# Two adapter-augmented linear layers with soft top-k routed low-rank output

A Trainium2 kernel in raw Bass, and a series of changes to it. Each change is traced through the code, then its result is given.

The kernel runs eight batches, in four pairs, through two linear layers with low-rank adapters and adds a low-rank term weighted by a soft top-k router. Most fp32 matmul operands are split into a high part, copied by the Scalar engine, and a low remainder, subtracted by the Vector engine or GpSimd, so that PE can sum three products in PSUM. The weights of `W0` land in a two-slot ring, are transposed into `w_t` in two halves, and are split into `w_hi` and `w_lo`, which hold two batches each. PE's `layer_a` produces a batch in `bank[b % 2]`; the Scalar engine saves it, PE turns it, and the split result feeds `low0` and the next layer. The engines run separate instruction streams, and counting semaphores such as `w_hi_done`, `w_lo0_done`, `c0_saved` and `c0t_lo_done` order every hand-over between them.

## The inputs

The reference program's inputs, by name, type and shape:

~~~text
x: float32 [8, 128, 512]
itok_B_3_7: int32 [8]
itok_B_1_7: int32 [8]
L0_cond_weight: float32 [8, 512, 512]
L0_ffn_weight: float32 [512, 512]
L0_ffn_bias: float32 [512]
L0_ffn_lora_A: float32 [3, 16, 512]
L0_ffn_lora_B: float32 [3, 512, 16]
L0_ffn_lora_start_indices: int32 [4]
L1_cond_weight: float32 [512, 512]
L1_cond_bias: float32 [512]
L1_cond_lora_a_weights: float32 [8, 16, 512]
L1_cond_lora_b_weights: float32 [8, 512, 16]
L1_cond_scaling_factors: float32 [8]
L1_ffn_W: float32 [512, 512]
L1_ffn_b: float32 [512]
L1_ffn_A: float32 [512, 32]
L1_ffn_Bmat: float32 [32, 512]
L1_ffn_LiMEs: float32 [8, 32]
~~~

## The kernel

This version passes the check below. Parts that the changes do not touch are left out, as marked.

~~~python
from contextlib import ExitStack
import concourse.bass as bass
from concourse import mybir
F32 = mybir.dt.float32
F32R = mybir.dt.float32r
I32 = mybir.dt.int32
ALU = mybir.AluOpType
ACT = mybir.ActivationFunctionType
AX = mybir.AxisListType
P = 128
Q = 32
EPS = 1e-6
GAMMA = 0.5
SOFT_TOPK_TEMP = 0.5
ALPHA = 16.0
def build(nc, x, id0, id1, W0, W1, bias1, A0, B0, starts, W2, b2, a1, B1, s1, W3, b3, A, Bmat, L, out):
    NB, S, D = x.shape
    NW = W0.shape[0]
    C = D // P
    TB = D // Q
    NL0, R0, _ = A0.shape
    NL1, R1, _ = a1.shape
    K0 = NL0 * R0
    K1 = NL1 * R1
    R = A.shape[1]
    NE = L.shape[0]
    NS = R + 2 * NE
    NP = NB // 2
    SCALING = ALPHA / R
    assert S == P and K1 == P and 2 * K0 <= P and D == 512 and 4 * R == P and NB % 2 == 0
    ctx = ExitStack()
    with ctx, nc.allow_non_contiguous_dma(reason="three vectors of a few hundred values"):
        def sb(name, shape, dt=F32):
            return ctx.enter_context(nc.sbuf_tensor(name, shape, dt))
        def sem(name):
            return ctx.enter_context(nc.semaphore(name))
        RING = 2
        w_in = sb("w_in", [P, RING, C * D])
        w_t = sb("w_t", [P, C * D])
        w_hi = sb("w_hi", [P, 2, C, D], F32R)
        w_lo = sb("w_lo", [P, 2, C, D], F32R)
        w1_hi = sb("w1_hi", [P, C, D], F32R)
        w1_lo = sb("w1_lo", [P, C, D], F32R)
# ... lines 44 to 53 left out
        with nc.sbuf_tensor("early", [P, (NP - 1) * 2 * C * 2 * S], F32) as early:
# ... lines 55 to 57 left out
        x1_lo = [x1_parts[:, i, 1] for i in range(NP - 1)]
        x1_hi.append(w_hi[:, 0, :, 0:2 * S])
        x1_lo.append(w_lo[:, 0, :, 0:2 * S])
        low0_hi = sb("low0_hi", [2 * K0, 2 * S], F32R)
        low0_lo = sb("low0_lo", [2 * K0, 2 * S], F32R)
# ... lines 63 to 114 left out
        def early_part(n):
            used[0] += n
            return early[:, used[0] - n:used[0]]
# ... lines 118 to 135 left out
        w_tok = x_in[0:NB * NE, NB * (NS + R):NB * (NS + R) + S]
        zs = w_t[:, 0:NB * P].rearrange("p (b g r) -> p b g r", b=NB, g=4)
        z_parts = c0_hi[:, 0].rearrange("p c s -> p (c s)").rearrange("p (b s) -> p b s", b=NB)
        out_sb = w_in[:, 1].rearrange("p (n d) -> p n d", d=D)
        bank = [ctx.enter_context(nc.psum_tensor(f"bank{n}", [P, D], F32)) for n in range(8)]
# ... lines 141 to 153 left out
        b1_hi_done, b1_lo_done = sem("b1_hi_done"), sem("b1_lo_done")
        w_turned, w_hi_done, w_lo0_done = sem("w_turned"), sem("w_hi_done"), sem("w_lo0_done")
        w1_turned, w1_hi_done, w1_lo_done = sem("w1_turned"), sem("w1_hi_done"), sem("w1_lo_done")
        w_lo1_done, w2_lo_pool = sem("w_lo1_done"), sem("w2_lo_pool")
        b2_hi_done, b2_lo_done = sem("b2_hi_done"), sem("b2_lo_done")
        x_turned, x_hi_done, x_lo_done = sem("x_turned"), sem("x_hi_done"), sem("x_lo_done")
# ... lines 160 to 184 left out
        out_ready, out_done = sem("out_ready"), sem("out_done")
        def halves(ap, h):
            return ap.rearrange("p (t c q) -> p c t q", c=C, q=Q)[:, :, TB // 2 * h:TB // 2 * (h + 1), :]
        def rows(ap, h):
            return ap[:, :, D // 2 * h:D // 2 * (h + 1)].rearrange("p c (t q) -> p c t q", q=Q)
        def chunk(ap, c):
            return ap[:, P * c:P * (c + 1)]
        def tok(ap, b):
            return ap[..., S * (b % 2):S * (b % 2 + 1)]
        def columns(step):
            return slice(0, D) if step < NB - 1 else slice(D // 2 * (step - NB + 1), D // 2 * (step - NB + 2))
        def f32(ap):
            return ap.bitcast(F32)
        def by_adapter(ap):
            return ap.rearrange("p c (n r) -> p c n r", n=NL1)
        def w1_in(e):
            return w1_t.rearrange("p (e m c q) -> p e c m q", e=4, m=C, c=C)[:, e]
        def w1_out(ap, e):
            return ap[:].rearrange("p c (m e q) -> p e c m q", e=4, m=C)[:, e]
        def w2_in(c):
            return w_in[:, w_slot("w2")[0], D * c:D * (c + 1)].rearrange("p (e m q) -> p m e q", e=4, m=C)
        def w2_out(ap, c):
            return ap[:, 1, c].rearrange("p (m e q) -> p m e q", e=4, m=C)
        order = ["w3", "w2", 0, 1, "w1"] + list(range(2, NB))
        def w_slot(b):
            n = order.index(b)
            return n % RING, 64 * (n // RING)
# ... lines 212 to 214 left out
        def _(sp):
            def load(name, dst, src):
                sp.dma_start(dst, src).then_inc(ld[name], 16)
                loads[name] = loads.get(name, 0) + 16
            def load_x(i):
                if i >= 1:
                    sp.wait_ge(x_turned, i)
                src = x[2 * i:2 * i + 2].rearrange("b (t q) (a j) -> a q (b t) j", q=Q, a=4)
                for a in range(4):
                    dst = x_in[Q * a:Q * (a + 1), :].rearrange("q (n j) -> q n j", j=P)
                    sp.dma_start(dst, src[a]).then_inc(x_landed, 16)
            def load_w(b):
# ... lines 227 to 253 left out
                if b == "w1":
                    src = W1.rearrange("(t q) (a j) -> a q t j", q=Q, a=4)
                else:
                    src = W0[bass.ds(w, 1)].rearrange("w (t q) (a j) -> a q (w t) j", q=Q, a=4)
                for a in range(4):
# ... lines 259 to 289 left out
            for n in range(4):
                sp.wait_ge(out_stored[n], 32 if n < 3 else 48)
        @block.gpsimd
        def _(pool):
            nc.gpsimd.memset(ident[:], 0.0).then_inc(ident_zero, 1)
            pool.wait_ge(ident_zero, 1)
            nc.gpsimd.affine_select(out=ident[:], in_=ident[:], compare_op=ALU.not_equal, fill=1.0, base=0,
                                    pattern=[[-1, P]], channel_multiplier=1).then_inc(ident_done, 1)
            nc.gpsimd.memset(ones2[:], 1.0).then_inc(ones_done, 1)
            nc.gpsimd.iota(iota_i[:, 0:1], [[0, 1]], base=0, channel_multiplier=1)
            nc.gpsimd.iota(iota_i[:, 1:1 + NB], [[1, NB]], base=0, channel_multiplier=0).then_inc(iota_done, 1)
            def x_low(i):
                if i >= 2:
                    pool.wait_ge(c0_ready, 2 * (i - 1))
                pool.wait_ge(x_hi_done, i + 1)
                view = x_t[:, i % 3].rearrange("p (n c q) -> p c n q", c=C, q=Q)
                split = [t.rearrange("p c (n q) -> p c n q", q=Q) for t in (x_hi[:, i % 2], x_lo[:, i % 2])]
                nc.gpsimd.tensor_tensor(split[1], view, f32(split[0]), ALU.subtract).then_inc(x_lo_done, 1)
            def x1_low(i, h):
                pool.wait_ge(x1_hi_done, 2 * i + h + 1)
                c = slice(2 * h, 2 * h + 2)
                nc.gpsimd.tensor_tensor(x1_lo[i][:, c], x1_t[:, c], f32(x1_hi[i][:, c]),
                                        ALU.subtract).then_inc(x1_lo_done, 1)
            def load(name, dst, src):
                nc.gpsimd.dma_start(dst, src).then_inc(ld[name], 16)
                loads[name] = loads.get(name, 0) + 16
            load("b2c", b2_c[:], b2.rearrange("(p c) -> p c", c=C))
            load("l", l_t[:], L.rearrange("e r -> r e"))
            load("s", s_c[:], s1.rearrange("(n one) -> n one", one=1).unsqueeze(1).to_broadcast([NL1, R1, 1]))
            load("b3", b3_c[R:R + NE, :], b3[0:NE].rearrange("(n one) -> n one", one=1))
            load("ids", ids_i[:], id1.partition_broadcast(P))
            load("starts", starts_i[:], starts.partition_broadcast(P))
            for c in (1, 3):
                pool.wait_ge(w2_hi_done, c + 1)
                nc.gpsimd.tensor_tensor(w2_out(w_lo, c), w2_in(c), f32(w2_out(w_hi, c)),
                                        ALU.subtract).then_inc(w2_lo_pool, 1)
            for n in range(NL0):
                load("b0", b0_in[:, :, n], B0[n].rearrange("(c p) r -> p c r", p=P))
            x_low(0)
            pool.wait_ge(ld["b0"], loads["b0"])
            for g in range(2):
                last = nc.gpsimd.tensor_copy(b0_row[:, :, g], b0_in.rearrange("p c n r -> p c (n r)"))
            last.then_inc(rows_ready, 1)
            def w_low(b):
                if b >= 2:
                    pool.wait_ge(c0_ready, b - 1)
                elif b == 1:
                    pool.wait_ge(ae_ready, 1)
                pool.wait_ge(w_hi_done, 2 * b + 2)
                nc.gpsimd.tensor_tensor(rows(w_lo[:, b % 2], 1), halves(w_t[:], 1), f32(rows(w_hi[:, b % 2], 1)),
                                        ALU.subtract).then_inc(w_lo1_done, 1)
            w_low(0)
            x_low(1)
            w_low(1)
            pool.wait_ge(m_ready, C)
            for e in range(4):
                pool.wait_ge(w1_hi_done, e + 1)
                nc.gpsimd.tensor_tensor(w1_out(w1_lo, e), w1_in(e), f32(w1_out(w1_hi, e)),
                                        ALU.subtract).then_inc(w1_lo_done, 1)
            pool.wait_ge(ld["lr"], loads["lr"])
            nc.gpsimd.affine_select(out=l_diag[:], in_=l_rep[:].unsqueeze(1).to_broadcast([NB * NE, NB, R]),
                                    compare_op=ALU.is_ge, fill=0.0, base=0, pattern=[[-NE, NB], [0, R]],
                                    channel_multiplier=1).then_inc(ldiag_step, 1)
            pool.wait_ge(ldiag_step, 1)
            nc.gpsimd.affine_select(out=l_diag[:], in_=l_diag[:], compare_op=ALU.is_ge, fill=0.0,
                                    base=NE - 1, pattern=[[NE, NB], [0, R]],
                                    channel_multiplier=-1).then_inc(ldiag_step, 1)
            for i in range(1, NP):
                w_low(2 * i + 1)
                if i + 1 < NP:
                    x_low(i + 1)
                    w_low(2 * i + 2)
                x1_low(i - 1, 0)
                x1_low(i - 1, 1)
        @block.scalar
        def _(act):
            def x_high(i):
                if i >= 2:
                    act.wait_ge(c0_ready, 2 * (i - 1))
                act.wait_ge(x_turned, i + 1)
                nc.scalar.copy(x_hi[:, i % 2].rearrange("p c (n q) -> p c n q", q=Q),
                               x_t[:, i % 3].rearrange("p (n c q) -> p c n q", c=C, q=Q)).then_inc(x_hi_done, 1)
            def w_high(b, half=range(2)):
                for h in half:
                    if b >= 2 and h == 0:
                        act.wait_ge(c0_ready, b - 1)
                    elif b == 1 and h == 0:
                        act.wait_ge(ae_ready, 1)
                    act.wait_ge(w_turned, 2 * b + h + 1)
                    nc.scalar.copy(rows(w_hi[:, b % 2], h), halves(w_t[:], h)).then_inc(w_hi_done, 1)
            def w1_high():
                act.wait_ge(m_ready, C)
                for e in range(4):
                    act.wait_ge(w1_turned, e // 2 + 1)
                    nc.scalar.copy(w1_out(w1_hi, e), w1_in(e)).then_inc(w1_hi_done, 1)
            def w3_high(c):
                act.wait_ge(w3t_ready, c + 1)
                nc.scalar.copy(w1_hi[:, c], bank[c][:]).then_inc(w3_hi_done, 1)
            def m_high(m):
                act.wait_ge(m_ready, m + 1)
                nc.scalar.copy(m_hi[:, m], bank[M_BANK[m]][:]).then_inc(m_hi_done, 1)
            def low0_high(i):
                act.wait_ge(masks_done, 1)
                act.wait_ge(low0_ready, i + 1)
                if i >= 1:
                    act.wait_ge(y_ready, 2 * i)
                for j in range(2):
                    at = slice(S * j, S * (j + 1))
                    last = nc.scalar.activation(low0_hi[:, at], bank[6][0:2 * K0, at], ACT.Copy,
                                                scale=mask0[0:2 * K0, 2 * i + j:2 * i + j + 1])
                last.then_inc(low0_hi_done, 1)
            def low1_high(i):
                act.wait_ge(low1_ready, i + 1)
                for j in range(2):
                    b = 2 * i + j
                    last = nc.scalar.activation(low1_hi[:, b], bank[7][:, S * j:S * (j + 1)], ACT.Copy,
                                                scale=mask1[:, b:b + 1])
                last.then_inc(low1_hi_done, 1)
            def save_c0(b):
                if b < 2:
                    act.wait_ge(aux_ready, 2)
                if b >= 2:
                    act.wait_ge(c0t_ready, b - 1)
                act.wait_ge(c0_ready, b + 1)
                nc.scalar.copy(c0_row[:, b % 2].rearrange("p (c a q) -> p a c q", c=C, a=4),
                               bank[b % 2][:].rearrange("p (a c q) -> p a c q", c=C, a=4)).then_inc(c0_saved, 1)
            def c0_high(b):
                if b >= 4:
                    act.wait_ge(y_ready, 2 * (b // 2 - 1))
                act.wait_ge(c0t_ready, b + 1)
                nc.scalar.copy(tok(c0_hi[:, (b // 2) % 2], b),
                               bank[2 + b % 2][:].rearrange("p (c s) -> p c s", s=S)).then_inc(c0t_hi_done, 1)
            def x1_high(i, h):
                act.wait_ge(x1_summed, 2 * i + h + 1)
                c = slice(2 * h, 2 * h + 2)
                nc.scalar.copy(x1_hi[i][:, c], x1_t[:, c]).then_inc(x1_hi_done, 1)
# ... lines 426 to 437 left out
            for c in range(C):
                act.wait_ge(w2_landed[c // 2], 16)
                nc.scalar.copy(w2_out(w_hi, c), w2_in(c)).then_inc(w2_hi_done, 1)
            x_high(0)
            act.wait_ge(al_ready, 1)
# ... lines 443 to 449 left out
            act.wait_ge(ld["s"], loads["s"])
            nc.scalar.activation(be_f, bank[7][:], ACT.Copy, scale=s_c[:, 0:1]).then_inc(be_scaled, 1)
            act.wait_ge(be_scaled, 1)
            nc.scalar.copy(be_hi[:], be_f).then_inc(be_scaled, 1)
            m_high(0)
            w_high(0)
            m_high(1)
            x_high(1)
            m_high(2)
            m_high(3)
            w_high(1, (0,))
            act.wait_ge(smalls_ready, 1)
            nc.scalar.activation(bes_f, bank[6][:, 0:NS], ACT.Copy, scale=s_c[:, 0:1]).then_inc(bes_saved, 1)
            w_high(1, (1,))
            nc.scalar.copy(ae_rows, bank[5][0:2 * NS, :]).then_inc(ae_saved, 1)
            w1_high()
            save_c0(0)
            act.wait_ge(aux_ready, 1)
            nc.scalar.copy(a0_t[:, :, 0:K0], bank[7][:, 0:C * K0].rearrange("p (c k) -> p c k", k=K0)).then_inc(aux_hi, 1)
            act.wait_ge(aux_ready, 2)
            nc.scalar.copy(b0_hi[:].rearrange("k (m e q) -> k m e q", e=4, m=C),
                           bank[6][0:2 * K0, :].rearrange("k (e m q) -> k m e q", e=4, m=C)).then_inc(aux_hi, 1)
            w_high(2)
            save_c0(1)
            c0_high(0)
            c0_high(1)
            act.wait_ge(aux_ready, 3)
            nc.scalar.copy(a1_hi[:], bank[5][:].rearrange("p (c k) -> p c k", k=K1)).then_inc(aux_hi, 1)
            act.wait_ge(bes_summed, 1)
            nc.scalar.copy(bes[:, 0:NS], bes_f).then_inc(bes_saved, 1)
            act.wait_ge(ae_summed, 1)
            nc.scalar.copy(ae[:, :, 0:NS], ae_f).then_inc(ae_saved, 1)
            act.wait_ge(ld["bm"], loads["bm"])
            nc.scalar.copy(bm_parts[:], bm4).then_inc(bm_hi_done, 1)
            for i in range(1, NP):
                w_high(2 * i + 1, (0,))
                save_c0(2 * i)
                low0_high(i - 1)
                w_high(2 * i + 1, (1,))
                if i >= 2:
                    low1_high(i - 2)
                if i + 1 < NP:
                    x_high(i + 1)
                    w_high(2 * i + 2)
                c0_high(2 * i)
                x1_high(i - 1, 0)
                save_c0(2 * i + 1)
                c0_high(2 * i + 1)
                x1_high(i - 1, 1)
            low0_high(NP - 1)
            low1_high(NP - 2)
            x1_high(NP - 1, 0)
            x1_high(NP - 1, 1)
            low1_high(NP - 1)
            act.wait_ge(sub_done, 1)
            nc.scalar.activation(ex[:], sub[:], ACT.Exp).then_inc(ex_done, 1)
            act.wait_ge(gate_in, 1)
            nc.scalar.activation(gate[:], gate[:], ACT.Exp, scale=-1.0 / SOFT_TOPK_TEMP).then_inc(gate_exp, 1)
            act.wait_ge(zp_hi_done, 1)
            hi2 = f32(zp_hi[:]).unsqueeze(2).to_broadcast([P, NB, 2, R])
            nc.scalar.copy(zs[:, :, 0:2, :], hi2).then_inc(zs_hi_done, 1)
            act.wait_ge(zst_ready, 1)
            nc.scalar.copy(z_parts[:, 0:4], bank[4][:].rearrange("p (b s) -> p b s", s=S)).then_inc(zst_saved, 1)
            act.wait_ge(zst_ready, 2)
            nc.scalar.copy(z_parts[:, 4:8], bank[5][:].rearrange("p (b s) -> p b s", s=S)).then_inc(zst_saved, 1)
        @block.vector
        def _(dve):
            def x_turn(i):
                dve.wait_ge(x_landed, 64 * (i + 1))
                if i >= 3:
                    dve.wait_ge(x1_summed, 2 * (i - 2))
                nc.vector.transpose(x_t[:, i % 3], x_in[:]).then_inc(x_turned, 1)
            def w_turn(b):
                slot, landed = w_slot(b)
                dve.wait_ge(w_landed[slot], landed)
                for h in range(2):
                    if b >= 1:
                        dve.wait_ge(w_hi_done, 2 * (b - 1) + h + 1)
                        dve.wait_ge(w_lo1_done if h == 1 else w_lo0_done, b)
                    half = slice(D * C // 2 * h, D * C // 2 * (h + 1))
                    nc.vector.transpose(w_t[:, half], w_in[:, slot, half]).then_inc(w_turned, 1)
            def w_low(b, h=0):
                if b >= 2:
                    dve.wait_ge(c0_ready, b - 1)
                elif b == 1:
                    dve.wait_ge(ae_ready, 1)
                dve.wait_ge(w_hi_done, 2 * b + h + 1)
                nc.vector.tensor_tensor(rows(w_lo[:, b % 2], h), halves(w_t[:], h), f32(rows(w_hi[:, b % 2], h)),
                                        ALU.subtract).then_inc(w_lo1_done if h else w_lo0_done, 1)
            def w1_turn():
                slot, landed = w_slot("w1")
                dve.wait_ge(w_landed[slot], landed)
                for h in range(2):
                    half = slice(D * C // 2 * h, D * C // 2 * (h + 1))
                    nc.vector.transpose(w1_t[:, half], w_in[:, slot, half]).then_inc(w1_turned, 1)
            def w3_low(c):
                dve.wait_ge(w3_hi_done, c + 1)
                nc.vector.tensor_tensor(w1_lo[:, c], bank[c][:], f32(w1_hi[:, c]),
                                        ALU.subtract).then_inc(w3_lo_done, 1)
            def c0_low(b):
                if b >= 4:
                    dve.wait_ge(y_ready, 2 * (b // 2 - 1))
                dve.wait_ge(c0t_hi_done, b + 1)
                nc.vector.tensor_tensor(tok(c0_lo[:, (b // 2) % 2], b),
                                        bank[2 + b % 2][:].rearrange("p (c s) -> p c s", s=S),
                                        f32(tok(c0_hi[:, (b // 2) % 2], b)), ALU.subtract).then_inc(c0t_lo_done, 1)
            def low0_low(i):
                if i >= 1:
                    dve.wait_ge(y_ready, 2 * i)
                dve.wait_ge(low0_hi_done, i + 1)
                for j in range(2):
                    at = slice(S * j, S * (j + 1))
                    last = nc.vector.scalar_tensor_tensor(low0_lo[:, at], bank[6][0:2 * K0, at],
                                                          mask0[0:2 * K0, 2 * i + j:2 * i + j + 1],
                                                          f32(low0_hi[:, at]), ALU.mult, ALU.subtract)
                last.then_inc(low0_lo_done, 1)
            def low1_low(i):
                dve.wait_ge(low1_hi_done, i + 1)
                for j in range(2):
                    b = 2 * i + j
                    last = nc.vector.scalar_tensor_tensor(low1_lo[:, b], bank[7][:, S * j:S * (j + 1)],
                                                          mask1[:, b:b + 1], f32(low1_hi[:, b]),
                                                          ALU.mult, ALU.subtract)
                last.then_inc(low1_lo_done, 1)
            def small_saved(i):
                dve.wait_ge(zt_ready, i + 1)
                nc.vector.tensor_scalar(z_t[:, 2 * S * i:2 * S * (i + 1)],
                                        bank[ZT_BANK[i]][0:2 * NS, 0:2 * S],
                                        bias_small[:, 0:1], None, ALU.add).then_inc(zt_saved, 1)
            def m_low(m):
                dve.wait_ge(m_hi_done, m + 1)
                nc.vector.tensor_tensor(m_lo[:, m], bank[M_BANK[m]][:], f32(m_hi[:, m]),
                                        ALU.subtract).then_inc(m_lo_done, 1)
            def x1_low(i):
                for h in range(2):
                    dve.wait_ge(x1_hi_done, 2 * i + h + 1)
                    c = slice(2 * h, 2 * h + 2)
                    nc.vector.tensor_tensor(x1_lo[i][:, c], x1_t[:, c], f32(x1_hi[i][:, c]),
                                            ALU.subtract).then_inc(x1_lo_done, 1)
            def x1_sum(i, h):
                dve.wait_ge(y_ready, 2 * i + h + 1)
                if i >= 1:
                    dve.wait_ge(x1_hi_done, 2 * (i - 1) + h + 1)
                    dve.wait_ge(x1_lo_done, 2 * (i - 1) + h + 1)
                for m in (2 * h, 2 * h + 1):
                    xt = x_t[:, i % 3].rearrange("p (n c q) -> p c n q", c=C, q=Q)[:, m]
                    y = bank[4 + h][:, 2 * S * (m % 2):2 * S * (m % 2 + 1)].rearrange("p (n q) -> p n q", q=Q)
                    last = nc.vector.scalar_tensor_tensor(x1_t[:, m].rearrange("p (n q) -> p n q", q=Q), y,
                                                          bias1_c[:, m:m + 1], xt, ALU.add, ALU.add)
                last.then_inc(x1_summed, 1)
            steps = [0]
            def masks():
                def step(ins):
                    steps[0] += 1
                    ins.then_inc(mask_step, 1)
# ... lines 605 to 626 left out
            dve.wait_ge(b2_hi_done, 1)
            nc.vector.tensor_tensor(b2_parts[:, :, 1], b2_c[:], f32(b2_parts[:, :, 0]), ALU.subtract).then_inc(b2_lo_done, 1)
            w3_low(0)
            w3_low(1)
            dve.wait_ge(b1_hi_done, 1)
            nc.vector.tensor_tensor(by_adapter(b1_lo), b1_row.rearrange("p n (c r) -> p c n r", c=C),
                                    f32(by_adapter(b1_hi)), ALU.subtract).then_inc(b1_lo_done, 1)
            w3_low(2)
            w3_low(3)
# ... lines 636 to 638 left out
            for c in (0, 2):
                dve.wait_ge(w2_hi_done, c + 1)
                nc.vector.tensor_tensor(w2_out(w_lo, c), w2_in(c), f32(w2_out(w_hi, c)),
                                        ALU.subtract).then_inc(w2_lo_done, 1)
            x_turn(0)
            masks()
            dve.wait_ge(small_hi_done, 1)
            nc.vector.tensor_tensor(small_parts[:, :, NS:2 * NS], small, f32(small_parts[:, :, 0:NS]),
                                    ALU.subtract).then_inc(small_lo_done, 1)
            w_turn(0)
            m_low(0)
            w_low(0)
            x_turn(1)
            dve.wait_ge(ld["bias"], loads["bias"])
            nc.vector.tensor_tensor(bias_all[:], bank[6][:], bias_all[:], ALU.add).then_inc(bias_done, 1)
            m_low(1)
            dve.wait_ge(be_scaled, 2)
            nc.vector.tensor_tensor(be_lo[:], be_f, f32(be_hi[:]), ALU.subtract).then_inc(be_done, 1)
            m_low(2)
            w_turn(1)
            m_low(3)
            w1_turn()
            w_low(1)
            dve.wait_ge(bes_saved, 1)
            nc.vector.scalar_tensor_tensor(bes_f, bank[6][:, NS:2 * NS], s_c[:, 0:1], bes_f, ALU.mult,
                                           ALU.add).then_inc(bes_summed, 1)
            nc.vector.tensor_reduce(bias_small[:], bank[6][0:2 * NS, 2 * NS:2 * NS + 2], AX.X,
                                    ALU.add).then_inc(bsm_step, 1)
            dve.wait_ge(ld["b3"], loads["b3"])
            dve.wait_ge(bsm_step, 1)
            nc.vector.tensor_tensor(bias_small[R:R + NE], bias_small[R:R + NE], b3_c[R:R + NE],
                                    ALU.add).then_inc(bsm_step, 1)
            w_turn(2)
            dve.wait_ge(aet_ready, 1)
            aet = bank[2][:, 0:2 * C * NS].rearrange("p (c n) -> p c n", n=2 * NS)
            nc.vector.tensor_copy(ae_f, aet[:, :, 0:NS]).then_inc(aet_saved, 1)
            dve.wait_ge(aet_saved, 1)
            nc.vector.tensor_tensor(ae_f, aet[:, :, NS:], ae_f, ALU.add).then_inc(ae_summed, 1)
            dve.wait_ge(aux_hi, 1)
            nc.vector.tensor_tensor(a0_t[:, :, K0:2 * K0], bank[7][:, 0:C * K0].rearrange("p (c k) -> p c k", k=K0),
                                    f32(a0_t[:, :, 0:K0]), ALU.subtract).then_inc(aux_lo, 1)
            dve.wait_ge(aux_hi, 2)
            nc.vector.tensor_tensor(b0_lo[:].rearrange("k (m e q) -> k m e q", e=4, m=C),
                                    bank[6][0:2 * K0, :].rearrange("k (e m q) -> k m e q", e=4, m=C),
                                    f32(b0_hi[:]).rearrange("k (m e q) -> k m e q", e=4, m=C),
                                    ALU.subtract).then_inc(aux_lo, 1)
            w_low(2)
            w_low(2, 1)
            c0_low(0)
            c0_low(1)
            w_turn(3)
            dve.wait_ge(ld["b1c"], loads["b1c"])
            for i in range(1, NP):
                if i >= 2:
                    w_turn(2 * i + 1)
                if i >= 2:
                    w_low(2 * i + 1)
                low0_low(i - 1)
                if i == 1:
                    w_low(2 * i + 1)
                    dve.wait_ge(aux_hi, 3)
                    nc.vector.tensor_tensor(a1_lo[:], bank[5][:].rearrange("p (c k) -> p c k", k=K1), f32(a1_hi[:]),
                                            ALU.subtract).then_inc(aux_lo, 1)
                if i + 1 < NP:
                    x_turn(i + 1)
                    w_turn(2 * i + 2)
                if i >= 2:
                    low1_low(i - 2)
                x1_sum(i - 1, 0)
                if i + 1 < NP:
                    w_low(2 * i + 2)
                c0_low(2 * i)
                if i == 1:
                    dve.wait_ge(bes_saved, 2)
                    nc.vector.tensor_tensor(bes[:, NS:2 * NS], bes_f, f32(bes[:, 0:NS]), ALU.subtract).then_inc(bes_done, 1)
                    dve.wait_ge(ae_saved, 2)
                    nc.vector.tensor_tensor(ae[:, :, NS:2 * NS], ae_f, f32(ae[:, :, 0:NS]),
                                            ALU.subtract).then_inc(ae_done, 1)
                    dve.wait_ge(bm_hi_done, 1)
                    for a in (1, 3):
                        at = slice(Q * a, Q * (a + 1))
                        nc.vector.tensor_tensor(bm_parts[at], bm4[at], f32(bm_parts[at]),
                                                ALU.subtract).then_inc(bm_done, 1)
                x1_sum(i - 1, 1)
                c0_low(2 * i + 1)
            dve.wait_ge(bsm_step, 2)
            small_saved(0)
            small_saved(1)
            low0_low(NP - 1)
            low1_low(NP - 2)
            x1_sum(NP - 1, 0)
            x1_sum(NP - 1, 1)
            def small_sum(h):
                dve.wait_ge(zr_ready, h + 1)
                ps = bank[ZR_BANK[h]][:, 0:4 * 2 * NS].rearrange("p (b n) -> p b n", n=2 * NS)
                nc.vector.tensor_copy(zr[:, 4 * h:4 * h + 4], ps[:, :, 0:NS]).then_inc(zr_step, 1)
                dve.wait_ge(zr_step, h + 1)
                nc.vector.tensor_tensor(zr[:, 4 * h:4 * h + 4], ps[:, :, NS:2 * NS], zr[:, 4 * h:4 * h + 4],
                                        ALU.add).then_inc(zr_done, 1)
            x1_low(NP - 1)
            small_saved(2)
            low1_low(NP - 1)
            small_sum(0)
            small_saved(3)
            small_sum(1)
            dve.wait_ge(zr_done, 2)
            nc.vector.tensor_reduce(top[:], zr[:, :, R:NS].rearrange("p b (g e) -> p g b e", g=2), AX.XY, ALU.max,
                                    apply_absolute_value=True).then_inc(top_done, 1)
            dve.wait_ge(topt_ready, 1)
            nc.vector.tensor_reduce(r2[:, 0:1], bank[4][0:2, 0:S].rearrange("p (n two) -> p n two", two=2)[:, :, 1],
                                    AX.X, ALU.max).then_inc(r_step, 1)
            dve.wait_ge(r_step, 1)
            nc.vector.tensor_scalar(r2[:, 1:2], r2[:, 0:1], EPS, None, ALU.max).then_inc(r_step, 1)
            dve.wait_ge(r_step, 2)
            nc.vector.reciprocal(r2[:, 0:1], r2[:, 1:2]).then_inc(r_step, 1)
            dve.wait_ge(r_step, 3)
            nc.vector.tensor_scalar(r2d[:], ident[0:2, 0:2], r2[:, 0:1], GAMMA, ALU.mult, ALU.mult).then_inc(r_done, 1)
            dve.wait_ge(rb_ready, 1)
            nc.vector.tensor_copy(r_b[:], bank[4][:, S:S + 2]).then_inc(lg_step, 1)
            dve.wait_ge(lg_step, 1)
# ... lines 759 to 766 left out
            dve.wait_ge(lg_step, 4)
            nc.vector.tensor_tensor(sub[:, :, 0:NE], lg[:], mx[:, :, 0:1].to_broadcast([P, NB, NE]), ALU.subtract)
            nc.vector.tensor_tensor(sub[:, :, NE:NE + 1], mx[:, :, 1:2], mx[:, :, 0:1], ALU.subtract).then_inc(sub_done, 1)
            dve.wait_ge(ex_done, 1)
            nc.vector.tensor_reduce(tot[:, 0], ex[:, :, 0:NE], AX.X, ALU.add).then_inc(prob_step, 1)
# ... lines 772 to 777 left out
            nc.vector.tensor_tensor(gate[:], prob[:, :, 0:NE], prob[:, :, NE:NE + 1].to_broadcast([P, NB, NE]),
                                    ALU.subtract).then_inc(gate_in, 1)
            dve.wait_ge(gate_exp, 1)
            nc.vector.tensor_scalar(gate[:], gate[:], 1.0, None, ALU.add).then_inc(prob_step, 1)
# ... lines 782 to 804 left out
            nc.vector.tensor_tensor(zs[:, :, 2:4, :], zp.unsqueeze(2).to_broadcast([P, NB, 2, R]),
                                    f32(zp_hi[:]).unsqueeze(2).to_broadcast([P, NB, 2, R]),
                                    ALU.subtract).then_inc(zs_lo_done, 1)
            for step in range(NB + 1):
                b, at = min(step, NB - 1), columns(step)
# ... lines 810 to 815 left out
        def _(pe):
            mm = nc.tensor.matmul
            def product(o, parts, rest=None, start=True, stop=True):
                for n, (st, mv) in enumerate(parts):
                    ins = mm(o, st, mv, start=start and n == 0, stop=stop and n == len(parts) - 1)
                return ins
            def three(hi, lo, mhi, mlo):
                return [(hi, mhi), (hi, mlo), (lo, mhi)]
            def wide(o, at, parts):
                for n, (st, mv) in enumerate(parts):
                    ins = mm(o[:, at:at + mv.shape[-1]], st, mv, start=n == 0, stop=n == len(parts) - 1)
                return ins
            def layer_a(b):
                i = b // 2
                if b >= 2:
                    pe.wait_ge(c0_saved, b - 1)
                else:
                    pe.wait_ge(m_lo_done, b + 1)
                pe.wait_ge(x_hi_done, i + 1)
                pe.wait_ge(x_lo_done, i + 1)
                pe.wait_ge(w_hi_done, 2 * b + 2)
                pe.wait_ge(w_lo0_done, b + 1)
                pe.wait_ge(w_lo1_done, b + 1)
                parts = []
                for c in range(C):
                    parts += three(tok(x_hi[:, i % 2, c], b), tok(x_lo[:, i % 2, c], b),
                                   w_hi[:, b % 2, c], w_lo[:, b % 2, c])
                product(bank[b % 2][:], parts).then_inc(c0_ready, 1)
            def turn_c0(b):
                pe.wait_ge(c0_saved, b + 1)
                if b >= 2:
                    pe.wait_ge(c0t_lo_done, b - 1)
                elif b == 1:
                    pe.wait_ge(m_lo_done, C)
                else:
                    pe.wait_ge(ae_summed, 1)
                for c in range(C):
                    last = nc.tensor.transpose(bank[2 + b % 2][:, S * c:S * (c + 1)], chunk(c0_row[:, b % 2], c),
                                               ident[:])
                last.then_inc(c0t_ready, 1)
            def low0(i):
                pe.wait_ge(c0t_lo_done, 2 * i + 2)
                if i >= 1:
                    pe.wait_ge(low0_lo_done, i)
                else:
                    pe.wait_ge(aux_lo, 2)
                parts = []
                for c in range(C):
                    parts += [(a0_t[:, c], c0_hi[:, i % 2, c]), (a0_t[:, c], c0_lo[:, i % 2, c])]
                product(bank[6][0:2 * K0, 0:2 * S], parts).then_inc(low0_ready, 1)
            def layer_b(i, h):
                if i >= 1:
                    pe.wait_ge(x1_summed, 2 * (i - 1) + h + 1)
                else:
                    pe.wait_ge(w1_hi_done, 4)
                    pe.wait_ge(w1_lo_done, 4)
                    if h == 0:
                        pe.wait_ge(small_done, 1)
                    else:
                        pe.wait_ge(aux_lo, 3)
                for m in (2 * h, 2 * h + 1):
# ... lines 877 to 886 left out
            def low1(i):
                pe.wait_ge(x1_lo_done, 2 * i + 2)
                if i >= 1:
                    pe.wait_ge(low1_lo_done, i)
                else:
                    pe.wait_ge(aux_lo, 3)
                parts = []
                for c in range(C):
                    parts += three(a1_hi[:, c], a1_lo[:, c], x1_hi[i][:, c], x1_lo[i][:, c])
                product(bank[7][:, 0:2 * S], parts).then_inc(low1_ready, 1)
# ... lines 897 to 929 left out
            for m in range(C):
                o = bank[M_BANK[m]]
                for c in range(C):
                    pe.wait_ge(w2_lo_pool if c % 2 else w2_lo_done, c // 2 + 1)
                    product(o[:], three(chunk(w_hi[:, 1, c], m), chunk(w_lo[:, 1, c], m), w1_hi[:, c], w1_lo[:, c]),
                            start=c == 0, stop=False)
                mm(o[:].rearrange("p (a m q) -> p m a q", a=4, m=C)[:, m], ident_r[:],
# ... lines 937 to 939 left out
            for c in range(C):
                parts += [(small_parts[:, c], w_hi[:, 1, c]), (small_parts[:, c], w_lo[:, 1, c])]
            product(bank[5][0:2 * NS, :], parts).then_inc(ae_ready, 1)
            pe.wait_ge(bias_done, 1)
# ... lines 944 to 984 left out
            def small_outputs(i):
                parts = []
                for c in range(C):
                    parts += [(ae[:, c], x1_hi[i][:, c]), (ae[:, c], x1_lo[i][:, c])]
                parts += [(bes[:], t[:, 2 * i:2 * i + 2].rearrange("p b s -> p (b s)")) for t in (low1_hi, low1_lo)]
                pe.wait_ge(low1_lo_done, i + 1)
                product(bank[ZT_BANK[i]][0:2 * NS, 0:2 * S], parts).then_inc(zt_ready, 1)
            def turn_small(i):
                pe.wait_ge(zt_saved, i + 1)
                for b in (2 * i, 2 * i + 1):
                    at = 2 * NS * (b % 4)
                    last = nc.tensor.transpose(bank[ZR_BANK[b // 4]][:, at:at + 2 * NS], z_t[:, S * b:S * (b + 1)],
                                               ident[0:2 * NS, 0:2 * NS])
                if i % 2 == 1:
                    last.then_inc(zr_ready, 1)
            def second_layer(b, chunks=range(C), step=None):
                i = b // 2
                o, at = OUT_BANK[b if step is None else step], columns(b if step is None else step)
                parts = []
                for c in chunks:
                    parts += three(tok(x1_hi[i][:, c], b), tok(x1_lo[i][:, c], b), m_hi[:, c, at], m_lo[:, c, at])
                if C - 1 in chunks:
                    parts += three(low1_hi[:, b], low1_lo[:, b], be_hi[:, at], be_lo[:, at])
                product(bank[o][:, at], parts, start=0 in chunks, stop=False)
            def routed(b, step=None):
                o, at = OUT_BANK[b if step is None else step], columns(b if step is None else step)
                product(bank[o][:, at], [(z_parts[:, b], bm_parts[:, at])], start=False).then_inc(out_ready, 1)
            pe.wait_ge(ae_done, 1)
# ... lines 1013 to 1068 left out
WARM_UP = 14
M_BANK = [0, 1, 2, 3]
ZT_BANK = [0, 1, 4, 5]
ZR_BANK = [6, 2]
OUT_BANK = [0, 1, 3, 2, 7, 6, 0, 1, 3]
_INS = ["x", "itok_B_3_7", "itok_B_1_7", "L0_cond_weight", "L0_ffn_weight", "L0_ffn_bias", "L0_ffn_lora_A",
# ... lines 1075 to 1077 left out
def kernel(**inputs):
# ... lines 1079 to 1083 left out
    for name in _INS:
# ... lines 1085 to 1088 left out
        args.append(nc.dram_tensor("in_" + name, a.shape, mybir.dt.from_np(a.dtype), kind="ExternalInput").ap())
    shape = inputs["x"].shape
    args.append(nc.dram_tensor("out_dram", shape, F32, kind="ExternalOutput").ap())
# ... lines 1092 to 1095 left out
~~~

## The check

Each version is built for the chip and then run in the instruction-level simulator with its race detector on. The run must end, and the outputs must be finite and agree with the reference within bounds. A version can fail by a data race (a PSUM bank conflict among them), a semaphore race, a deadlock, NaN or inf, wrong values, a read of memory that it has not written, or a refusal by the build. The simulator fills memory that was never written with NaN and refuses most reads of bytes that still belong to an earlier tile.

## Change 1, to the kernel above

~~~diff
--- before.py
+++ after.py
@@ -330,7 +330,7 @@
             for g in range(2):
                 last = nc.gpsimd.tensor_copy(b0_row[:, :, g], b0_in.rearrange("p c n r -> p c (n r)"))
             last.then_inc(rows_ready, 1)
-            def w_low(b):
+            def w_low(b, h=1):
                 if b >= 2:
                     pool.wait_ge(c0_ready, b - 1)
                 elif b == 1:
@@ -355,7 +355,7 @@
                                     base=NE - 1, pattern=[[NE, NB], [0, R]],
                                     channel_multiplier=-1).then_inc(ldiag_step, 1)
             for i in range(1, NP):
-                w_low(2 * i + 1)
+                w_low(2 * i + 1, 0 if i == 1 else 1)
                 if i + 1 < NP:
                     x_low(i + 1)
                     w_low(2 * i + 2)
@@ -483,8 +483,11 @@
             nc.scalar.copy(bm_parts[:], bm4).then_inc(bm_hi_done, 1)
             for i in range(1, NP):
                 w_high(2 * i + 1, (0,))
+                if i == 1:
+                    low0_high(i - 1)
                 save_c0(2 * i)
-                low0_high(i - 1)
+                if i >= 2:
+                    low0_high(i - 1)
                 w_high(2 * i + 1, (1,))
                 if i >= 2:
                     low1_high(i - 2)
@@ -677,15 +680,13 @@
             dve.wait_ge(aux_hi, 1)
             nc.vector.tensor_tensor(a0_t[:, :, K0:2 * K0], bank[7][:, 0:C * K0].rearrange("p (c k) -> p c k", k=K0),
                                     f32(a0_t[:, :, 0:K0]), ALU.subtract).then_inc(aux_lo, 1)
+            c0_low(0)
+            c0_low(1)
             dve.wait_ge(aux_hi, 2)
             nc.vector.tensor_tensor(b0_lo[:].rearrange("k (m e q) -> k m e q", e=4, m=C),
                                     bank[6][0:2 * K0, :].rearrange("k (e m q) -> k m e q", e=4, m=C),
                                     f32(b0_hi[:]).rearrange("k (m e q) -> k m e q", e=4, m=C),
                                     ALU.subtract).then_inc(aux_lo, 1)
-            w_low(2)
-            w_low(2, 1)
-            c0_low(0)
-            c0_low(1)
             w_turn(3)
             dve.wait_ge(ld["b1c"], loads["b1c"])
             for i in range(1, NP):
@@ -695,7 +696,7 @@
                     w_low(2 * i + 1)
                 low0_low(i - 1)
                 if i == 1:
-                    w_low(2 * i + 1)
+                    w_low(2 * i + 1, 1)
                     dve.wait_ge(aux_hi, 3)
                     nc.vector.tensor_tensor(a1_lo[:], bank[5][:].rearrange("p (c k) -> p c k", k=K1), f32(a1_hi[:]),
                                             ALU.subtract).then_inc(aux_lo, 1)
~~~

The change gives the GpSimd `w_low` a parameter `h`, edits the batch-3 calls on both engines, removes the Vector calls `w_low(2)` and `w_low(2, 1)`, and moves `c0_low(0)`, `c0_low(1)` and `low0_high(0)` earlier. Two things are to be checked: whether both halves of `w_lo` for batch 2 are written and counted before `layer_a(2)`, and whether GpSimd's `w_low(3, 0)` writes half 0 and increments `w_lo0_done`.

`layer_a(2)` waits for `w_lo0_done` and `w_lo1_done` at `b + 1`, which is 3. Vector's `w_low(0)` and `w_low(1)` bring the first to 2; GpSimd's two calls bring the second to 2. The removed `w_low(2)` and `w_low(2, 1)` wrote both halves and gave each third count.

Next on Vector, the first half of `w_turn(3)` waits `dve.wait_ge(w_lo1_done if h == 1 else w_lo0_done, b)`: 3, with 2 present. Vector's next half-0 call, `w_low(4)`, stands behind that wait in a strict FIFO queue (the Trainium skill, "PSUM — Partial Sum Buffer"). Vector therefore waits for itself. `w_turned` stays at 6, so Scalar's `w_high(3, (0,))` lacks its 7, and PE stays at `layer_a(2)`.

GpSimd's body still names `rows(w_lo[:, b % 2], 1)` and adds to `w_lo1_done`; `h` is unused. Its `w_low(3, 0)` would write half 1, as Vector's `w_low(3, 1)` does. That second fault is not reached: both calls need `w_hi_done` 8, which stops at 6. The machine stands still first.

Verdict: it deadlocks.

Result: the version deadlocked.

~~~text
DeadlockException: Deadlock detected!
simulate(): machine quiescent with 8 timeline(s) still parked — deadlock:
  Core 0: DVE waits for an instruction of its own.
  Core 0: DVE is stuck at I-796 (StreamTranspose, kernel.py:533): w_lo0_done (Sem146) is 2 and must be >= 3. DVE I-823 (TensorTensor, kernel.py:540) would add 1, but comes 17 instructions after this wait, on the same engine; 3 more instructions would add to it.
  Core 0: PE is stuck at I-1290 (EventSemaphore, just before kernel.py:821): w_lo0_done (Sem146) is 2 and must be >= 3. DVE I-823 (TensorTensor, kernel.py:540) would add 1, but comes 17 instructions after I-796, where DVE is stuck; 3 more instructions would add to it.
[cut]
~~~

## Change 2, to the kernel above

~~~diff
--- before.py
+++ after.py
@@ -330,14 +330,14 @@
             for g in range(2):
                 last = nc.gpsimd.tensor_copy(b0_row[:, :, g], b0_in.rearrange("p c n r -> p c (n r)"))
             last.then_inc(rows_ready, 1)
-            def w_low(b):
+            def w_low(b, h=1):
                 if b >= 2:
                     pool.wait_ge(c0_ready, b - 1)
                 elif b == 1:
                     pool.wait_ge(ae_ready, 1)
-                pool.wait_ge(w_hi_done, 2 * b + 2)
-                nc.gpsimd.tensor_tensor(rows(w_lo[:, b % 2], 1), halves(w_t[:], 1), f32(rows(w_hi[:, b % 2], 1)),
-                                        ALU.subtract).then_inc(w_lo1_done, 1)
+                pool.wait_ge(w_hi_done, 2 * b + h + 1)
+                nc.gpsimd.tensor_tensor(rows(w_lo[:, b % 2], h), halves(w_t[:], h), f32(rows(w_hi[:, b % 2], h)),
+                                        ALU.subtract).then_inc(w_lo1_done if h else w_lo0_done, 1)
             w_low(0)
             x_low(1)
             w_low(1)
@@ -355,7 +355,7 @@
                                     base=NE - 1, pattern=[[NE, NB], [0, R]],
                                     channel_multiplier=-1).then_inc(ldiag_step, 1)
             for i in range(1, NP):
-                w_low(2 * i + 1)
+                w_low(2 * i + 1, 0 if i == 1 else 1)
                 if i + 1 < NP:
                     x_low(i + 1)
                     w_low(2 * i + 2)
@@ -674,18 +674,18 @@
             nc.vector.tensor_copy(ae_f, aet[:, :, 0:NS]).then_inc(aet_saved, 1)
             dve.wait_ge(aet_saved, 1)
             nc.vector.tensor_tensor(ae_f, aet[:, :, NS:], ae_f, ALU.add).then_inc(ae_summed, 1)
+            w_low(2)
+            w_low(2, 1)
             dve.wait_ge(aux_hi, 1)
             nc.vector.tensor_tensor(a0_t[:, :, K0:2 * K0], bank[7][:, 0:C * K0].rearrange("p (c k) -> p c k", k=K0),
                                     f32(a0_t[:, :, 0:K0]), ALU.subtract).then_inc(aux_lo, 1)
+            c0_low(0)
+            c0_low(1)
             dve.wait_ge(aux_hi, 2)
             nc.vector.tensor_tensor(b0_lo[:].rearrange("k (m e q) -> k m e q", e=4, m=C),
                                     bank[6][0:2 * K0, :].rearrange("k (e m q) -> k m e q", e=4, m=C),
                                     f32(b0_hi[:]).rearrange("k (m e q) -> k m e q", e=4, m=C),
                                     ALU.subtract).then_inc(aux_lo, 1)
-            w_low(2)
-            w_low(2, 1)
-            c0_low(0)
-            c0_low(1)
             w_turn(3)
             dve.wait_ge(ld["b1c"], loads["b1c"])
             for i in range(1, NP):
@@ -695,7 +695,7 @@
                     w_low(2 * i + 1)
                 low0_low(i - 1)
                 if i == 1:
-                    w_low(2 * i + 1)
+                    w_low(2 * i + 1, 1)
                     dve.wait_ge(aux_hi, 3)
                     nc.vector.tensor_tensor(a1_lo[:], bank[5][:].rearrange("p (c k) -> p c k", k=K1), f32(a1_hi[:]),
                                             ALU.subtract).then_inc(aux_lo, 1)
~~~

The change lets the GpSimd `w_low` take either half, gives it half 0 of batch 3 and the Vector engine half 1, and moves Vector's batch-2 `w_low` and `c0_low` calls earlier. Two things are to be checked: whether `w_lo0_done` and `w_lo1_done` each count one write per batch in batch order, and whether `c0t_hi_done` can reach 2 before the Vector engine writes `b0_lo`.

`w_lo0_done` takes 1 to 3 from Vector's `w_low(0)`, `w_low(1)` and `w_low(2)`, 4 from GpSimd's `w_low(3, 0)`, and 5 from Vector's `w_low(4)`. `w_lo1_done` takes 1 and 2 from GpSimd, 3 and 4 from Vector's `w_low(2, 1)` and `w_low(3, 1)`, and 5 from GpSimd's `w_low(4)`. GpSimd's `w_low(3, 0)` waits for `w_hi_done` 7, hence for `w_turn(3)`, which waits for `w_lo0_done` 3. `w_turn(4)` waits for 4 on each half before it overwrites `w_t`. Both batch-3 writers wait for `c0_ready` 2, so `layer_a(1)` has finished with `w_lo[:, 1]`. Each count stands for one batch, in order.

`c0_high(0)` and `c0_high(1)` wait for `c0t_ready` 1 and 2. `turn_c0(0)` needs `c0_saved` 1 and `ae_summed` 1; `turn_c0(1)` needs `c0_saved` 2 and `m_lo_done` 4. Vector signals `ae_summed` and `m_lo_done` before the moved calls. The moved `w_low(2)` pair waits for `c0_ready` 1 and for `w_hi_done` 5 and 6, from `w_high(2)`, whose `w_turned` 6 comes from the earlier `w_turn(2)`. `b0_lo` supplies the second `aux_lo`, which `low0(0)` awaits behind `c0t_lo_done` 2. Thus `c0t_hi_done` reaches 2 without needing `b0_lo`.

Verdict: it passes the check.

Result: the version passed the check.

## Change 3, on top of change 2

This one passes the check and is taken as given; some later changes start from it.

~~~diff
--- before.py
+++ after.py
@@ -482,9 +482,12 @@
             act.wait_ge(ld["bm"], loads["bm"])
             nc.scalar.copy(bm_parts[:], bm4).then_inc(bm_hi_done, 1)
             for i in range(1, NP):
+                if i == 1:
+                    low0_high(i - 1)
                 w_high(2 * i + 1, (0,))
                 save_c0(2 * i)
-                low0_high(i - 1)
+                if i >= 2:
+                    low0_high(i - 1)
                 w_high(2 * i + 1, (1,))
                 if i >= 2:
                     low1_high(i - 2)
@@ -694,13 +697,14 @@
                 if i >= 2:
                     w_low(2 * i + 1)
                 low0_low(i - 1)
+                if i + 1 < NP:
+                    x_turn(i + 1)
                 if i == 1:
                     w_low(2 * i + 1, 1)
                     dve.wait_ge(aux_hi, 3)
                     nc.vector.tensor_tensor(a1_lo[:], bank[5][:].rearrange("p (c k) -> p c k", k=K1), f32(a1_hi[:]),
                                             ALU.subtract).then_inc(aux_lo, 1)
                 if i + 1 < NP:
-                    x_turn(i + 1)
                     w_turn(2 * i + 2)
                 if i >= 2:
                     low1_low(i - 2)
@@ -714,13 +718,14 @@
                     dve.wait_ge(ae_saved, 2)
                     nc.vector.tensor_tensor(ae[:, :, NS:2 * NS], ae_f, f32(ae[:, :, 0:NS]),
                                             ALU.subtract).then_inc(ae_done, 1)
+                x1_sum(i - 1, 1)
+                c0_low(2 * i + 1)
+                if i == 1:
                     dve.wait_ge(bm_hi_done, 1)
                     for a in (1, 3):
                         at = slice(Q * a, Q * (a + 1))
                         nc.vector.tensor_tensor(bm_parts[at], bm4[at], f32(bm_parts[at]),
                                                 ALU.subtract).then_inc(bm_done, 1)
-                x1_sum(i - 1, 1)
-                c0_low(2 * i + 1)
             dve.wait_ge(bsm_step, 2)
             small_saved(0)
             small_saved(1)
~~~

## Change 4, on top of change 3

~~~diff
--- before.py
+++ after.py
@@ -482,9 +482,9 @@
             act.wait_ge(ld["bm"], loads["bm"])
             nc.scalar.copy(bm_parts[:], bm4).then_inc(bm_hi_done, 1)
             for i in range(1, NP):
+                w_high(2 * i + 1, (0,))
                 if i == 1:
                     low0_high(i - 1)
-                w_high(2 * i + 1, (0,))
                 save_c0(2 * i)
                 if i >= 2:
                     low0_high(i - 1)
@@ -697,14 +697,13 @@
                 if i >= 2:
                     w_low(2 * i + 1)
                 low0_low(i - 1)
-                if i + 1 < NP:
-                    x_turn(i + 1)
                 if i == 1:
                     w_low(2 * i + 1, 1)
                     dve.wait_ge(aux_hi, 3)
                     nc.vector.tensor_tensor(a1_lo[:], bank[5][:].rearrange("p (c k) -> p c k", k=K1), f32(a1_hi[:]),
                                             ALU.subtract).then_inc(aux_lo, 1)
                 if i + 1 < NP:
+                    x_turn(i + 1)
                     w_turn(2 * i + 2)
                 if i >= 2:
                     low1_low(i - 2)
@@ -718,14 +717,13 @@
                     dve.wait_ge(ae_saved, 2)
                     nc.vector.tensor_tensor(ae[:, :, NS:2 * NS], ae_f, f32(ae[:, :, 0:NS]),
                                             ALU.subtract).then_inc(ae_done, 1)
-                x1_sum(i - 1, 1)
-                c0_low(2 * i + 1)
-                if i == 1:
                     dve.wait_ge(bm_hi_done, 1)
                     for a in (1, 3):
                         at = slice(Q * a, Q * (a + 1))
                         nc.vector.tensor_tensor(bm_parts[at], bm4[at], f32(bm_parts[at]),
                                                 ALU.subtract).then_inc(bm_done, 1)
+                x1_sum(i - 1, 1)
+                c0_low(2 * i + 1)
             dve.wait_ge(bsm_step, 2)
             small_saved(0)
             small_saved(1)
~~~

The change puts `low0_high(0)` between `w_high(3, (0,))` and `save_c0(2)`, returns `x_turn(2)` to just before `w_turn(4)`, and returns the `bm_parts` subtractions to before `x1_sum(0, 1)`. Two things are to be checked: whether `low0(0)` can signal `low0_ready` without `c0_saved` reaching 3, and whether `w_hi_done` can reach the count that `w_low(3, 1)` awaits before `x_turn(2)` runs.

`low0(0)` waits for `c0t_lo_done` 2 and `aux_lo` 2. On Vector, `c0_low(0)` and `c0_low(1)` still stand between the `a0_t` and `b0_lo` subtractions, so all four increments come before `low0_low(0)`. `turn_c0(0)` and `turn_c0(1)` ask for `c0_saved` 1 and 2, both given before Scalar's loop. The chain never asks for the third save, so `low0_high(0)` can precede `save_c0(2)`. The `w_high(3, (0,))` in front of it needs `c0_ready` 2 and `w_turned` 7, and `w_turn(3)` precedes Vector's loop.

`w_low(3, 1)` waits for `w_hi_done` 8, signalled by `w_high(3, (1,))`. That call needs `w_turned` 8, again from `w_turn(3)`, and stands behind `save_c0(2)`. The save needs `c0t_ready` 1 and `c0_ready` 3. `layer_a(2)` asks for `x_hi_done` and `x_lo_done` 2, `w_hi_done` 6 and both low counts at 3, all of the first two pairs' data or batch 2's weights. Scalar's wait for `x_turned` 3 belongs to `x_high(2)`, behind `w_high(3, (1,))`. So 8 is reached before `x_turn(2)`.

The `bm_parts` subtractions wait for `bm_hi_done` 1, signalled before Scalar's loop.

Verdict: it passes the check.

Result: the version passed the check.

## Change 5, on top of change 3

~~~diff
--- before.py
+++ after.py
@@ -482,9 +482,9 @@
             act.wait_ge(ld["bm"], loads["bm"])
             nc.scalar.copy(bm_parts[:], bm4).then_inc(bm_hi_done, 1)
             for i in range(1, NP):
+                w_high(2 * i + 1, (0,))
                 if i == 1:
                     low0_high(i - 1)
-                w_high(2 * i + 1, (0,))
                 save_c0(2 * i)
                 if i >= 2:
                     low0_high(i - 1)
@@ -682,8 +682,6 @@
             dve.wait_ge(aux_hi, 1)
             nc.vector.tensor_tensor(a0_t[:, :, K0:2 * K0], bank[7][:, 0:C * K0].rearrange("p (c k) -> p c k", k=K0),
                                     f32(a0_t[:, :, 0:K0]), ALU.subtract).then_inc(aux_lo, 1)
-            c0_low(0)
-            c0_low(1)
             dve.wait_ge(aux_hi, 2)
             nc.vector.tensor_tensor(b0_lo[:].rearrange("k (m e q) -> k m e q", e=4, m=C),
                                     bank[6][0:2 * K0, :].rearrange("k (e m q) -> k m e q", e=4, m=C),
@@ -697,14 +695,13 @@
                 if i >= 2:
                     w_low(2 * i + 1)
                 low0_low(i - 1)
-                if i + 1 < NP:
-                    x_turn(i + 1)
                 if i == 1:
                     w_low(2 * i + 1, 1)
                     dve.wait_ge(aux_hi, 3)
                     nc.vector.tensor_tensor(a1_lo[:], bank[5][:].rearrange("p (c k) -> p c k", k=K1), f32(a1_hi[:]),
                                             ALU.subtract).then_inc(aux_lo, 1)
                 if i + 1 < NP:
+                    x_turn(i + 1)
                     w_turn(2 * i + 2)
                 if i >= 2:
                     low1_low(i - 2)
@@ -718,14 +715,13 @@
                     dve.wait_ge(ae_saved, 2)
                     nc.vector.tensor_tensor(ae[:, :, NS:2 * NS], ae_f, f32(ae[:, :, 0:NS]),
                                             ALU.subtract).then_inc(ae_done, 1)
-                x1_sum(i - 1, 1)
-                c0_low(2 * i + 1)
-                if i == 1:
                     dve.wait_ge(bm_hi_done, 1)
                     for a in (1, 3):
                         at = slice(Q * a, Q * (a + 1))
                         nc.vector.tensor_tensor(bm_parts[at], bm4[at], f32(bm_parts[at]),
                                                 ALU.subtract).then_inc(bm_done, 1)
+                x1_sum(i - 1, 1)
+                c0_low(2 * i + 1)
             dve.wait_ge(bsm_step, 2)
             small_saved(0)
             small_saved(1)
~~~

The change puts `low0_high(0)` between `w_high(3, (0,))` and `save_c0(2)`, returns `x_turn(2)` and the `bm_parts` subtractions to their earlier positions, and removes `c0_low(0)` and `c0_low(1)`. Two things are to be checked: whether `c0_lo` for batches 0 and 1 is written and `c0t_lo_done` reaches 2 for `low0(0)`, and whether `low0_ready` can reach 1 without `save_c0(2)`.

`low0(0)` reads `c0_lo[:, 0, c]` and waits `pe.wait_ge(c0t_lo_done, 2 * i + 2)`, a count of 2. The removed `c0_low(0)` and `c0_low(1)` wrote that slot and supplied the two increments. The next call on Vector is `c0_low(2)`, in the first loop trip, after `low0_low(0)` and `x1_sum(0, 0)`.

Vector's `low0_low(0)` waits for `low0_hi_done` 1. Scalar's `low0_high(0)` would signal it but waits for `low0_ready` 1. PE's `low0(0)` would signal that but waits for `c0t_lo_done` 2 and finds 0. The first new increment, `c0_low(2)`, is behind `low0_low(0)` on Vector, so the circle Vector, Scalar, PE, Vector is closed.

`low0(0)` names no `c0_saved`, and `aux_lo` 2 is still supplied by `a0_t` and `b0_lo`; the position before `save_c0(2)` is not the obstacle. A second fault is that `c0_lo` for batches 0 and 1 stays unwritten. PE is held at the wait before it could read those bytes, so the deadlock is met first.

Verdict: it deadlocks.

Result: the version deadlocked.

~~~text
DeadlockException: Deadlock detected!
simulate(): machine quiescent with 10 timeline(s) still parked — deadlock:
  Core 0: DVE waits for ACT, ACT waits for PE, PE waits for DVE.
  Core 0: DVE is stuck at I-804 (TensorScalarPtr, kernel.py:565): low0_hi_done (Sem163) is 0 and must be >= 1. ACT I-577 (Activation, kernel.py:398) would add 1, but comes 1 instruction after I-576, where ACT is stuck; 3 more instructions would add to it.
  Core 0: ACT is stuck at I-576 (Activation, kernel.py:398): low0_ready (Sem162) is 0 and must be >= 1. PE I-1314 (Matmult, kernel.py:821) would add 1, but comes 8 instructions after I-1306, where PE is stuck; 3 more instructions would add to it.
[cut]
~~~

## Change 6, on top of change 2

~~~diff
--- before.py
+++ after.py
@@ -355,7 +355,7 @@
                                     base=NE - 1, pattern=[[NE, NB], [0, R]],
                                     channel_multiplier=-1).then_inc(ldiag_step, 1)
             for i in range(1, NP):
-                w_low(2 * i + 1, 0 if i == 1 else 1)
+                w_low(2 * i + 1)
                 if i + 1 < NP:
                     x_low(i + 1)
                     w_low(2 * i + 2)
@@ -694,13 +694,14 @@
                 if i >= 2:
                     w_low(2 * i + 1)
                 low0_low(i - 1)
+                if i + 1 < NP:
+                    x_turn(i + 1)
                 if i == 1:
                     w_low(2 * i + 1, 1)
                     dve.wait_ge(aux_hi, 3)
                     nc.vector.tensor_tensor(a1_lo[:], bank[5][:].rearrange("p (c k) -> p c k", k=K1), f32(a1_hi[:]),
                                             ALU.subtract).then_inc(aux_lo, 1)
                 if i + 1 < NP:
-                    x_turn(i + 1)
                     w_turn(2 * i + 2)
                 if i >= 2:
                     low1_low(i - 2)
~~~

The change makes the first GpSimd `w_low` call of the loop use its default half, leaves Vector's `w_low(3, 1)` in place, and issues `x_turn(2)` before that call. Two things are to be checked: whether each half of `w_lo` for batch 3 is written once and counted in its own semaphore before `layer_a(3)`, and whether `x_landed` can reach 192 before `w_low(3, 1)` runs.

GpSimd's signature is `def w_low(b, h=1)`, so `w_low(2 * i + 1)` with `i` 1 now handles half 1 of batch 3: it writes `rows(w_lo[:, 1], 1)` and adds to `w_lo1_done`. Vector's `w_low(3, 1)` writes the same region and adds to the same semaphore. Both wait for `c0_ready` 2 and `w_hi_done` 8, and neither waits for the other. The engines synchronize only through semaphores (the Trainium skill, "Trainium Architecture — The Big Picture"), so one `w_hi_done` count releases two unordered writes to one buffer.

Half 0 of batch 3 has lost its writer. `w_lo0_done` holds 3 from Vector's `w_low(0)`, `w_low(1)` and `w_low(2)`, while `w_turn(4)` wants 4. That second fault lies behind `w_low(3, 1)` on Vector, so the colliding writes are met first.

`x_turn(2)` waits for `x_landed` 192, three loads of four DMAs of 16. `load_x(2)` needs `x_turned` 2, already given by `x_turn(0)` and `x_turn(1)`. In its new position `x_turn(2)` precedes Vector's write to `w_lo`; it does not order the two writes.

Verdict: it fails with a data race.

Result: the version failed with a data race.

~~~text
RaceCondition: Single-core race (core 0)
WRITE(w_lo) without proper synchronization with prior op WRITE(w_lo) which is DVE instruction #57, but this WRITE is only synchronized with DVE instructions through #53.
Prior Instruction I-814 : DVE TensorTensor wait:S[w_hi_done]>=8 out=[dt.float32r@w_lo_set+2304:[[4096, 128], [512, 4], [1, 256]]] in=[dt.float32@w_t_set+1024:[[2048, 128], [32, 4], [128, 8], [1, 32]], dt.float32@w_hi_set+2304:[[4096, 128], [512, 4], [1, 256]]] op=AluOpType.subtract  update:S[w_lo1_done]++1
Current Instruction I-443 :  PL TensorTensor wait:S[w_hi_done]>=8 out=[dt.float32r@w_lo_set+2304:[[4096, 128], [512, 4], [1, 256]]] in=[dt.float32@w_t_set+1024:[[2048, 128], [32, 4], [128, 8], [1, 32]], dt.float32@w_hi_set+2304:[[4096, 128], [512, 4], [1, 256]]] op=AluOpType.subtract  update:S[w_lo1_done]++1
~~~
